# Conditioned pooling, attention and mixture-of-experts layer over eight 512-token blocks

A Trainium2 kernel in raw Bass, and a series of changes to it. Each change is traced through the code, then its result is given.

The kernel handles 4096 tokens as 8 blocks of 512, each engine running its own instruction stream and ordered against the others only by named semaphores. A prologue of 33 units rounds the expert weights into high and low parts and runs the attention steps of block 0. Each engine then loops over the blocks, and in unit `p` it does its share of expert pair `p` (unit 32 is the shared expert) together with attention step `p` of the following block. Attention shares banks `A0`, `A1` and `A2`; gate and up products alternate over `G` and `U`, and the down products accumulate in `Y` until the vector engine adds `x2` and writes `y`. Routing weights go through `cw_feat` to DRAM and come back broadcast into the four slots of `cwb`.

## The inputs

The reference program's inputs, by name, type and shape:

~~~text
x: float32 [128, 32, 128]
itok_B_0_2: int32 [128]
itok_B_0_63: int32 [128]
L0_cond_W1: float32 [128, 32]
L0_cond_b1: float32 [32]
L0_cond_v: float32 [32]
L0_attn_W_kv_down: float32 [128, 128]
L0_attn_W_k_up: float32 [128, 128]
L0_attn_W_v_up: float32 [128, 128]
L0_attn_W_q: float32 [128, 128]
L0_attn_W_q_rope: float32 [128, 32]
L0_attn_W_k_rope: float32 [128, 32]
L0_attn_W_o: float32 [128, 128]
L0_cond2_W: float32 [64, 128, 128]
L0_cond2_b: float32 [64, 128]
L0_ffn_gate_w: float32 [64, 128]
L0_ffn_gate_bias: float32 [64]
L0_ffn_We_gate: float32 [64, 128, 64]
L0_ffn_We_up: float32 [64, 128, 64]
L0_ffn_We_down: float32 [64, 64, 128]
L0_ffn_Ws_gate: float32 [128, 64]
L0_ffn_Ws_up: float32 [128, 64]
L0_ffn_Ws_down: float32 [64, 128]
~~~

## The kernel

This version passes the check below.

~~~python
import numpy as np
import concourse.bass as bass
from concourse import mybir
from concourse.alu_op_type import AluOpType as ALU
from contextlib import ExitStack
F32 = mybir.dt.float32
F32R = mybir.dt.float32r
I32 = mybir.dt.int32
ACT = mybir.ActivationFunctionType
AX = mybir.AxisListType.X
P = 128
D = 128
SEQ = 32
NSEQ = 128
HEADS, HD = 16, 8
ROPE = 32
TOK = 512
NBLK = NSEQ * SEQ // TOK
TILES = TOK // P
SPT = P // SEQ
SPB = TOK // SEQ
CATS = 64
E, F = 64, 64
GROUPS, PER_GROUP, TOP_GROUPS, TOP_K = 8, 8, 4, 8
ROUTE_SCALE = 2.5
NPAIR = E // 2
UNITS = NPAIR + 1
ATT_SCALE = 1.0 / float(np.sqrt(HD + ROPE))
MASKED = -1.0e30
HG = 4
NG = HEADS // HG
VC = HD + 1
W_COLS, W_TOTAL = {}, 0
for _n, _w in (("kv", D), ("q", D), ("k", D), ("v", D), ("o", D), ("qr", 2 * ROPE), ("kr", 2 * ROPE),
               ("w1", 32), ("gate", E)):
    W_COLS[_n] = (W_TOTAL, _w)
    W_TOTAL += _w
C_COLS, C_TOTAL = {}, 0
for _n, _w in (("ident", P), ("head_of_group", HG), ("group", NG), ("causal", SEQ), ("neg0", SEQ), ("neg1", SEQ),
               ("neg2", SEQ), ("count", 3), ("cos", SEQ), ("sin", SEQ), ("lower", GROUPS * GROUPS), ("index", 1)):
    C_COLS[_n] = (C_TOTAL, _w)
    C_TOTAL += _w
def shape_constants():
    c = np.zeros((P, C_TOTAL), np.float32)
    def col(name):
        a, w = C_COLS[name]
        return c[:, a:a + w]
    p = np.arange(P)
    j = (p % SEQ)[:, None]
    l = np.arange(SEQ)[None, :]
    col("ident")[:] = np.eye(P)
    col("head_of_group")[:] = (p % 32 // HD)[:, None] == np.arange(HG)
    col("group")[:] = (p // 32)[:, None] == np.arange(NG)
    col("causal")[:] = np.where(l <= j, 0.0, MASKED)
    for name, seen in (("neg0", l <= j), ("neg1", l >= j), ("neg2", l != j)):
        col(name)[:] = np.where(seen, 0.0, MASKED)
        col("count")[:, int(name[-1])] = seen.sum(1)
    inv = (1.0 / np.float32(10000.0) ** (np.arange(0, ROPE, 2, dtype=np.float32) / ROPE)).astype(np.float32)
    angle = np.outer(inv, np.arange(SEQ, dtype=np.float32)).astype(np.float32)
    half = p % ROPE % (ROPE // 2)
    col("cos")[:] = np.cos(angle)[half]
    col("sin")[:] = np.sin(angle)[half] * np.where(p % ROPE < ROPE // 2, -1.0, 1.0)[:, None]
    g = np.arange(GROUPS)
    col("lower")[:] = (g[None, :] < g[:, None]).reshape(1, -1)
    col("index")[:, 0] = p
    return c
def adaln_attention_moe(nc, x_tok, x_feat, prompt, cats, cond_w, cond_b, weights, consts, b1v, gate_bias,
                        we_gate, we_up, we_down, ws_gu, ws_down, out):
    ctx = ExitStack()
    with ctx:
        def sb(name, shape, dt=F32):
            return ctx.enter_context(nc.sbuf_tensor(name, shape, dt))
        def sem(name):
            return ctx.enter_context(nc.semaphore(name))
        w = sb("w", [P, W_TOTAL])
        c = sb("c", [P, C_TOTAL])
        W = {n: w[:, a:a + k] for n, (a, k) in W_COLS.items()}
        C = {n: c[:, a:a + k] for n, (a, k) in C_COLS.items()}
        wg_hi, wg_lo = sb("wg_hi", [P, UNITS, P], F32R), sb("wg_lo", [P, UNITS, P], F32R)
        wu_hi, wu_lo = sb("wu_hi", [P, UNITS, P], F32R), sb("wu_lo", [P, UNITS, P], F32R)
        wd_hi, wd_lo = sb("wd_hi", [P, UNITS, D], F32R), sb("wd_lo", [P, UNITS, D], F32R)
        bv = sb("bv", [32, 2])
        vrep = sb("vrep", [32, P])
        gbias = sb("gbias", [P, E])
        cat_bias = sb("cat_bias", [CATS, D])
        cat_row = sb("cat_row", [CATS, NSEQ], I32)
        onehot = sb("onehot", [CATS, NSEQ])
        pt_i = sb("pt_i", [P, NSEQ // SPT], I32)
        pt_f = sb("pt_f", [P, 4, NSEQ // SPT])
        neg = sb("neg", [P, NSEQ // SPT, SEQ])
        cnt = sb("cnt", [P, 2, NSEQ // SPT])
        xt = sb("xt", [P, TILES, D])
        xf = sb("xf", [P, TOK])
        s_t = sb("s_t", [P, TILES, HEADS * SEQ])
        th = s_t[0:32, 0, :]
        pool_p = s_t[:, 1, 0:TILES * SEQ].rearrange("p (t l) -> p t l", l=SEQ)
        pool_pt = sb("pool_pt", [P, TILES, SPT, SEQ])
        small = sb("small", [P, 16])
        h_feat = sb("h_feat", [P, TOK])
        ckv = sb("ckv", [P, TOK])
        q_grp = sb("q_grp", [P, NG, TOK])
        k_blk = sb("k_blk", [P, HG, TOK])
        wcat = k_blk[:, :, :].rearrange("p a b -> p (a b)").rearrange("p (s h) -> p s h", h=D)
        v_blk = sb("v_blk", [P, TILES, SPT, NG, HG * VC])
        pt_sb = sb("pt_sb", [P, 2, NG * P])
        rot = pt_sb[0:2 * ROPE]
        qk_rope = sb("qk_rope", [ROPE, 2, TOK])
        rope_mask = sb("rope_mask", [P, TILES, SEQ])
        head_max = sb("head_max", [P, TILES, HEADS])
        rden = sb("rden", [P, TILES, HEADS])
        att = ckv[:, :].rearrange("p (t h d) -> p t h d", t=TILES, h=HEADS)
        att_feat = h_feat
        x2_next = sb("x2_next", [P, TOK])
        c2 = sb("c2", [P, TOK])
        score = sb("score", [P, TILES, E])
        biased = sb("biased", [P, TILES, E])
        rt = sb("rt", [P, 3, TILES * E])
        best = sb("best", [P, TILES, 8])
        cw = sb("cw", [P, TILES, E])
        cw_feat = sb("cw_feat", [2 * E, TOK // 2])
        cat_reg = cat_row[0:1, :]
        c_hi, c_lo = sb("c_hi", [P, TOK], F32R), sb("c_lo", [P, TOK], F32R)
        x2 = sb("x2", [P, TOK])
        NCW = 4
        cwb = sb("cwb", [P, NCW, TOK])
        act_w = sb("act_w", [P, 2, TOK])
        hid = sb("hid", [P, 2, TOK])
        hid_hi, hid_lo = sb("hid_hi", [P, 2, TOK], F32R), sb("hid_lo", [P, 2, TOK], F32R)
        y = sb("y", [P, TOK])
        stage = cwb
        cw_dram = nc.dram_tensor("cw_scratch", [E, NSEQ * SEQ], F32).ap()
        def bank(name):
            return ctx.enter_context(nc.psum_tensor(name, [P, 512], F32))
        A0, A1, A2 = bank("A0"), bank("A1"), bank("A2")
        G = [bank("G0"), bank("G1")]
        U = [bank("U0"), bank("U1")]
        Y = bank("Y")
        S = {}
        for name in """consts_in small_in stage_in0 stage_in1 stage_in2 stage_in3 split_hi split_lo setup pe_x
                xt_in xf_in wcat_in cw_stored out_stored cwb_in0 cwb_in1 cwb_in2 cwb_in3
                hidden_ps tanh_done score_ps pool_sub pool_exp pool_prob pooled_ps h_ready ckv_ps q_ps ckv_ready q_ready
                rope_ps rope_ready k_ps k_ready v_ps v_ready rope_score_ps rope_mask_ready score_tile_ps biased_tile
                sub_tile prob_tile probT_ps probT_ready av_ps att_ready attT_ps attT_ready wo_ps x2_ready c2_ps c2_ready
                gate_ps tanh_gate cw_ready cwT_ps cwT_ready dve_chain
                c_hi_ready c_lo_ready x2_moved gate_done silu_done up_done weighted hid_ready hi_ready lo_ready
                down_done y_ready""".split():
            S[name] = sem(name)
        stage_in = [S[f"stage_in{i}"] for i in range(4)]
        cwb_in = [S[f"cwb_in{i}"] for i in range(4)]
        def wait(eng, name, value):
            if not (isinstance(value, int) and value <= 0):
                eng.wait_ge(S[name], value)
        NSPLIT = 24
        CHAIN_SETUP = 15
        CHAIN = 40
        block = ctx.enter_context(nc.Block())
        @block.sync
        def _(sp):
            sp.dma_start(w[:, :], weights).then_inc(S["consts_in"], 16)
            sp.dma_start(c[:, :], consts).then_inc(S["consts_in"], 16)
            for dst, src in ((bv[:, :], b1v), (gbias[:, :], gate_bias.to_broadcast([P, E])), (cat_bias[:, :], cond_b),
                             (cat_row[:, :], cats.to_broadcast([CATS, NSEQ])), (pt_i[:, :], prompt)):
                sp.dma_start(dst, src).then_inc(S["consts_in"], 16)
            def attention_loads(p, blk):
                if p == 0:
                    wait(sp, "pooled_ps", blk)
                    sp.dma_start(xt[:, :, :], x_tok[:, bass.ds(blk * TILES, TILES), :]).then_inc(S["xt_in"], 16)
                    wait(sp, "x2_ready", blk)
                    sp.dma_start(xf[:, :], x_feat[:, bass.ds(blk * TOK, TOK)]).then_inc(S["xf_in"], 16)
                if 18 <= p < 26:
                    for s in range(2 * (p - 18), 2 * (p - 18) + 2):
                        cat = sp.value_load(cat_reg[0:1, bass.ds(blk * SPB + s, 1)], min_val=0, max_val=CATS - 1)
                        if s == 0:
                            sp.wait_ge(S["score_tile_ps"], blk * TILES + TILES)
                        sp.dma_start(wcat[:, s, :], cond_w[bass.ds(cat * D, D), :]).then_inc(S["wcat_in"], 16)
                if p == 32:
                    sp.wait_ge(S["cwT_ready"], blk + 1)
                    dst = cw_dram[:, bass.ds(blk * TOK, TOK)].rearrange("e (u two n) -> e u two n", two=2, n=P)
                    for i in range(2):
                        sp.dma_start(dst[:, :, i, :], cw_feat[E * i:E * i + E, :].rearrange("e (u n) -> e u n", n=P))\
                            .then_inc(S["cw_stored"], 16)
            def cwb_load(p, b):
                src = cw_dram[2 * p:2 * p + 2, bass.ds(b * TOK, TOK)].unsqueeze(1).to_broadcast([2, F, TOK])
                sp.dma_start(cwb[:, p % NCW, :], src).then_inc(cwb_in[p % NCW], 16)
            sp.wait_ge(S["consts_in"], 16 * 7)
            for p in range(UNITS):
                if p < NSPLIT:
                    if p >= 4:
                        sp.wait_ge(S["split_lo"], p - 3)
                    src = (we_gate, we_up, we_down)[p // 8][:, bass.ts(p % 8, TOK)]
                    sp.dma_start(stage[:, p % 4, :], src).then_inc(stage_in[p % 4], 16)
                elif p == NSPLIT:
                    sp.wait_ge(S["split_lo"], p - 3)
                    sp.dma_start(stage[:, 0, 0:2 * F], ws_gu).then_inc(stage_in[0], 16)
                    sp.dma_start(stage[0:F, 0, 2 * F:2 * F + D], ws_down).then_inc(S["small_in"], 16)
                attention_loads(p, 0)
            def experts_loads(b, following):
                sp.wait_ge(S["cw_stored"], 32 * b + 32)
                for p in range(UNITS):
                    if p < NPAIR:
                        if p >= NCW:
                            sp.wait_ge(S["weighted"], b * NPAIR + p - NCW + 1)
                        elif p == 0:
                            wait(sp, "weighted", b * NPAIR)
                            if isinstance(b, int) and b == 0:
                                sp.wait_ge(S["split_lo"], NSPLIT + 1)
                        cwb_load(p, b)
                    if following is not None:
                        attention_loads(p, following)
            with sp.Fori(0, NBLK - 1) as b:
                sp.wait_ge(S["split_lo"], NSPLIT + 1)
                experts_loads(b, b + 1)
            experts_loads(NBLK - 1, None)
            sp.wait_ge(S["out_stored"], 16 * NBLK)
        @block.scalar
        def _(act):
            def attention_step(p, blk):
                if p == 0:
                    act.wait_ge(S["hidden_ps"], blk + 1)
                    nc.scalar.activation(th, A0[0:32, :], ACT.Tanh, bias=bv[:, 0:1]).then_inc(S["tanh_done"], 1)
                elif p == 4:
                    act.wait_ge(S["pool_sub"], blk + 1)
                    nc.scalar.activation(pool_p, pool_p, ACT.Exp).then_inc(S["pool_exp"], 1)
                elif p == 7:
                    act.wait_ge(S["pooled_ps"], blk + 1)
                    nc.scalar.copy(h_feat[:, :], A0[:, :]).then_inc(S["h_ready"], 1)
                elif p == 9:
                    act.wait_ge(S["ckv_ps"], blk + 1)
                    nc.scalar.copy(ckv[:, :], A1[:, :]).then_inc(S["ckv_ready"], 1)
                    act.wait_ge(S["q_ps"], blk + 1)
                    for g in range(NG):
                        last = nc.scalar.mul(q_grp[:, g, :], A2[:, :], C["group"][:, g:g + 1])
                    last.then_inc(S["q_ready"], 1)
                elif p == 11:
                    act.wait_ge(S["k_ps"], blk + 1)
                    for h in range(HG):
                        last = nc.scalar.mul(k_blk[:, h, :], A2[:, :], C["head_of_group"][:, h:h + 1])
                    last.then_inc(S["k_ready"], 1)
                elif p == 18:
                    for t in range(TILES):
                        act.wait_ge(S["sub_tile"], blk * TILES + t + 1)
                        nc.scalar.activation(s_t[:, t, :], s_t[:, t, :], ACT.Exp, scale=ATT_SCALE)\
                            .then_inc(S["prob_tile"], 1)
                elif 19 <= p < 23:
                    t = p - 19
                    act.wait_ge(S["probT_ps"], blk * TILES + t + 1)
                    if t >= 2:
                        act.wait_ge(S["av_ps"], blk * TILES + t - 1)
                    nc.scalar.copy(pt_sb[:, t % 2, :], A1[:, :]).then_inc(S["probT_ready"], 1)
                elif p == 24:
                    act.wait_ge(S["attT_ps"], blk + 1)
                    nc.scalar.copy(att_feat[:, :], A1[:, :]).then_inc(S["attT_ready"], 1)
                elif p == 26:
                    act.wait_ge(S["c2_ps"], blk + 1)
                    nc.scalar.copy(c2[:, :], A1[:, :]).then_inc(S["c2_ready"], 1)
                elif p == 27:
                    act.wait_ge(S["gate_ps"], blk + 1)
                    nc.scalar.activation(score[:, :, :].rearrange("p t e -> p (t e)"), A2[:, 0:TILES * E], ACT.Tanh,
                                         scale=0.5).then_inc(S["tanh_gate"], 1)
                elif p == 32:
                    act.wait_ge(S["cwT_ps"], blk + 1)
                    wait(act, "cw_stored", blk * 32)
                    nc.scalar.copy(cw_feat[:, :], A0[:, 0:TOK // 2]).then_inc(S["cwT_ready"], 1)
            def switch(blk):
                wait(act, "up_done", blk * UNITS)
                act.wait_ge(S["c2_ready"], blk + 1)
                nc.scalar.copy(c_hi[:, :], c2[:, :]).then_inc(S["c_hi_ready"], 1)
            act.wait_ge(S["consts_in"], 16 * 7)
            for p in range(UNITS):
                if p < NSPLIT:
                    act.wait_ge(stage_in[p % 4], 16 * (p // 4 + 1))
                    hi = (wg_hi, wu_hi, wd_hi)[p // 8]
                    nc.scalar.copy(hi[:, 4 * (p % 8):4 * (p % 8) + 4, :].rearrange("p a b -> p (a b)"),
                                   stage[:, p % 4, :]).then_inc(S["split_hi"], 1)
                elif p == NSPLIT:
                    act.wait_ge(stage_in[0], 16 * (NSPLIT // 4 + 1))
                    act.wait_ge(S["small_in"], 16)
                    nc.scalar.copy(wg_hi[:, NPAIR, 0:F], stage[:, 0, 0:F])
                    nc.scalar.copy(wu_hi[:, NPAIR, 0:F], stage[:, 0, F:2 * F])
                    nc.scalar.copy(wd_hi[0:F, NPAIR, :], stage[0:F, 0, 2 * F:2 * F + D]).then_inc(S["split_hi"], 1)
                attention_step(p, 0)
            switch(0)
            def experts(b, following):
                def rounded(p):
                    act.wait_ge(S["hid_ready"], b * UNITS + p + 1)
                    if p >= 2:
                        act.wait_ge(S["down_done"], b * UNITS + p - 1)
                    n = P if p < NPAIR else F
                    nc.scalar.copy(hid_hi[0:n, p % 2, :], hid[0:n, p % 2, :]).then_inc(S["hi_ready"], 1)
                for p in range(UNITS):
                    act.wait_ge(S["gate_done"], b * UNITS + p + 1)
                    if p < NPAIR:
                        nc.scalar.activation(G[p % 2][:, :], G[p % 2][:, :], ACT.Silu).then_inc(S["silu_done"], 1)
                    else:
                        act.wait_ge(S["hid_ready"], b * UNITS + p - 1)
                        nc.scalar.activation(act_w[0:F, p % 2, :], G[p % 2][0:F, :], ACT.Silu)\
                            .then_inc(S["silu_done"], 1)
                    if p >= 1:
                        rounded(p - 1)
                    if following is not None:
                        attention_step(p, following)
                rounded(UNITS - 1)
                if following is not None:
                    switch(following)
                act.wait_ge(S["y_ready"], b + 1)
                act.dma_start(out[:, bass.ds(b * TOK, TOK)], y[:, :]).then_inc(S["out_stored"], 16)
            with act.Fori(0, NBLK - 1) as b:
                experts(b, b + 1)
            experts(NBLK - 1, None)
        @block.gpsimd
        def _(pool):
            def attention_step(p, blk):
                if 14 <= p < 18:
                    t = p - 14
                    pool.wait_ge(S["biased_tile"], blk * TILES + t + 1)
                    s = s_t[:, t, :].rearrange("p (h k) -> p h k", k=SEQ)
                    nc.gpsimd.tensor_sub(s, s, head_max[:, t, :].unsqueeze(2).to_broadcast([P, HEADS, SEQ]))\
                        .then_inc(S["sub_tile"], 1)
            def switch(blk):
                wait(pool, "up_done", blk * UNITS)
                pool.wait_ge(S["c_hi_ready"], blk + 1)
                nc.gpsimd.tensor_sub(c_lo[:, :], c2[:, :], c_hi[:, :].bitcast(F32)).then_inc(S["c_lo_ready"], 1)
            pool.memset(pool_pt[:, :, :, :], 0.0)
            nc.gpsimd.memset(v_blk[:, :, :, :, :], 0.0).then_inc(S["setup"], 1)
            pool.wait_ge(S["setup"], 1)
            v_ones = v_blk[:, :, :, :, :].rearrange("p t s c m -> p (t s c) m")
            for r in range(HG):
                last = nc.gpsimd.memset(v_ones[32 * r:32 * r + 32, :, r * VC + HD:r * VC + VC], 1.0)
            last.then_inc(S["setup"], 1)
            pool.wait_ge(S["setup"], 2)
            for p in range(UNITS):
                if p <= NSPLIT:
                    pool.wait_ge(S["split_hi"], p + 1)
                if p < NSPLIT:
                    hi, lo = ((wg_hi, wg_lo), (wu_hi, wu_lo), (wd_hi, wd_lo))[p // 8]
                    hi, lo = (a[:, 4 * (p % 8):4 * (p % 8) + 4, :].rearrange("p a b -> p (a b)") for a in (hi, lo))
                    nc.gpsimd.tensor_sub(lo, stage[:, p % 4, :], hi.bitcast(F32)).then_inc(S["split_lo"], 1)
                elif p == NSPLIT:
                    nc.gpsimd.tensor_sub(wg_lo[:, NPAIR, 0:F], stage[:, 0, 0:F], wg_hi[:, NPAIR, 0:F].bitcast(F32))
                    nc.gpsimd.tensor_sub(wu_lo[:, NPAIR, 0:F], stage[:, 0, F:2 * F], wu_hi[:, NPAIR, 0:F].bitcast(F32))
                    nc.gpsimd.tensor_sub(wd_lo[0:F, NPAIR, :], stage[0:F, 0, 2 * F:2 * F + D],
                                         wd_hi[0:F, NPAIR, :].bitcast(F32)).then_inc(S["split_lo"], 1)
                attention_step(p, 0)
            switch(0)
            def experts(b, following):
                for p in range(UNITS):
                    pool.wait_ge(S["hi_ready"], b * UNITS + p + 1)
                    if p >= 2:
                        pool.wait_ge(S["down_done"], b * UNITS + p - 1)
                    n = P if p < NPAIR else F
                    nc.gpsimd.tensor_sub(hid_lo[0:n, p % 2, :], hid[0:n, p % 2, :],
                                         hid_hi[0:n, p % 2, :].bitcast(F32)).then_inc(S["lo_ready"], 1)
                    if following is not None:
                        attention_step(p, following)
                if following is not None:
                    switch(following)
            with pool.Fori(0, NBLK - 1) as b:
                experts(b, b + 1)
            experts(NBLK - 1, None)
        @block.vector
        def _(dve):
            steps = [0]
            def chain(ins, blk):
                steps[0] += 1
                ins.then_inc(S["dve_chain"], 1)
                dve.wait_ge(S["dve_chain"], CHAIN_SETUP + blk * CHAIN + steps[0])
            def attention_step(p, blk):
                if p == 0:
                    steps[0] = 0
                if p == 3:
                    dve.wait_ge(S["score_ps"], blk + 1)
                    for s in range(SPT):
                        q = slice(32 * s, 32 * s + 32)
                        sc = A1[q, :].rearrange("p (t s l) -> p t s l", t=TILES, s=SPT)[:, :, s, :]
                        last = nc.vector.tensor_add(pool_p[q], sc, neg[q, bass.ds(blk * TILES, TILES), :])
                    chain(last, blk)
                    chain(nc.vector.tensor_reduce(small[:, 0:TILES], pool_p, AX, ALU.max), blk)
                    nc.vector.tensor_sub(pool_p, pool_p, small[:, 0:TILES].unsqueeze(2).to_broadcast([P, TILES, SEQ]))\
                        .then_inc(S["pool_sub"], 1)
                elif p == 5:
                    dve.wait_ge(S["pool_exp"], blk + 1)
                    chain(nc.vector.tensor_reduce(small[:, 4:4 + TILES], pool_p, AX, ALU.add), blk)
                    chain(nc.vector.tensor_mul(small[:, 4:4 + TILES], small[:, 4:4 + TILES],
                                               cnt[:, 0, bass.ds(blk * TILES, TILES)]), blk)
                    chain(nc.vector.reciprocal(small[:, 8:8 + TILES], small[:, 4:4 + TILES]), blk)
                    chain(nc.vector.tensor_mul(pool_p, pool_p,
                                               small[:, 8:8 + TILES].unsqueeze(2).to_broadcast([P, TILES, SEQ])), blk)
                    for s in range(SPT):
                        q = slice(32 * s, 32 * s + 32)
                        last = nc.vector.transpose(pool_pt[q, :, s, :], pool_p[q])
                    last.then_inc(S["pool_prob"], 1)
                elif p == 10:
                    dve.wait_ge(S["rope_ps"], blk + 1)
                    for i, (ps, table) in enumerate(((A0, "cos"), (A1, "sin"))):
                        ins = nc.vector.tensor_mul(
                            rot[:, i, :].rearrange("p (s t) -> p s t", t=SEQ),
                            ps[0:2 * ROPE, :].rearrange("p (s t) -> p s t", t=SEQ),
                            C[table][0:2 * ROPE].unsqueeze(1).to_broadcast([2 * ROPE, SPB, SEQ]))
                    chain(ins, blk)
                    nc.vector.tensor_add(qk_rope[:, 0, :], rot[0:ROPE, 0, :], rot[0:ROPE, 1, :])
                    nc.vector.tensor_add(qk_rope[:, 1, :], rot[ROPE:2 * ROPE, 0, :], rot[ROPE:2 * ROPE, 1, :])\
                        .then_inc(S["rope_ready"], 1)
                elif p == 12:
                    dve.wait_ge(S["v_ps"], blk + 1)
                    for s in range(SPT):
                        for r in range(HG):
                            src = A0[32 * s:32 * s + 32, :].rearrange("p (t c r d) -> p t c r d", t=TILES, c=NG, r=HG)
                            dst = v_blk[32 * r:32 * r + 32, :, s, :, r * VC:r * VC + HD]
                            last = nc.vector.tensor_copy(dst, src[:, :, :, r, :])
                    last.then_inc(S["v_ready"], 1)
                elif p == 13:
                    dve.wait_ge(S["rope_score_ps"], blk + 1)
                    chain(nc.vector.tensor_add(rope_mask[:, :, :],
                                               A1[:, 0:TILES * SEQ].rearrange("p (t k) -> p t k", k=SEQ),
                                               C["causal"].unsqueeze(1).to_broadcast([P, TILES, SEQ])), blk)
                    dve.sem_inc(S["rope_mask_ready"], 1)
                elif 14 <= p < 18:
                    t = p - 14
                    ps = (A2, A0)[t % 2]
                    dve.wait_ge(S["score_tile_ps"], blk * TILES + t + 1)
                    s = s_t[:, t, :].rearrange("p (h k) -> p h k", k=SEQ)
                    chain(nc.vector.tensor_add(s, ps[:, :].rearrange("p (h k) -> p h k", k=SEQ),
                                               rope_mask[:, t, :].unsqueeze(1).to_broadcast([P, HEADS, SEQ])), blk)
                    nc.vector.tensor_reduce(head_max[:, t, :], s, AX, ALU.max).then_inc(S["biased_tile"], 1)
                elif 20 <= p < 24:
                    t = p - 20
                    ps = (A0, A2)[t % 2][:, 0:HEADS * VC].rearrange("p (h m) -> p h m", m=VC)
                    dve.wait_ge(S["av_ps"], blk * TILES + t + 1)
                    chain(nc.vector.reciprocal(rden[:, t, :], ps[:, :, HD]), blk)
                    nc.vector.tensor_mul(att[:, t, :, :], ps[:, :, 0:HD],
                                         rden[:, t, :].unsqueeze(2).to_broadcast([P, HEADS, HD])).then_inc(S["att_ready"], 1)
                elif p == 25:
                    dve.wait_ge(S["wo_ps"], blk + 1)
                    nc.vector.tensor_add(x2_next[:, :], A0[:, :], xf[:, :]).then_inc(S["x2_ready"], 1)
                elif p == 28:
                    routing_groups(blk)
                elif p == 29:
                    routing_experts(blk)
                elif p == 30:
                    for t in range(TILES):
                        last = nc.vector.max(best[:, t, :], biased[:, t, :])
                    chain(last, blk)
                elif p == 31:
                    routing_weights(blk)
                    assert steps[0] == CHAIN, steps[0]
            flat = biased[:, :, :].rearrange("p t (g e) -> p (t g) e", e=PER_GROUP)
            TG = TILES * GROUPS
            def scratch(i, a, n, width):
                return rt[:, i, a:a + n * width].rearrange("p (n w) -> p n w", w=width)
            def routing_groups(blk):
                dve.wait_ge(S["tanh_gate"], blk + 1)
                chain(nc.vector.tensor_scalar(score[:, :, :], score[:, :, :], 0.5, 0.5, ALU.mult, ALU.add), blk)
                chain(nc.vector.tensor_add(biased[:, :, :], score[:, :, :],
                                           gbias[:, :].unsqueeze(1).to_broadcast([P, TILES, E])), blk)
                v, width, low, at = flat, PER_GROUP // 2, None, 0
                while width:
                    a, b = v[:, :, 0:width], v[:, :, width:2 * width]
                    hi_o = scratch(0, at, TG, width)
                    lo_o = scratch(1, at, TG, width)
                    nc.vector.tensor_tensor(hi_o, a, b, ALU.max)
                    chain(nc.vector.tensor_tensor(lo_o, a, b, ALU.min), blk)
                    if low is not None:
                        other = scratch(2, 0, TG, width)
                        chain(nc.vector.tensor_tensor(other, low[:, :, 0:width], low[:, :, width:2 * width], ALU.max), blk)
                        chain(nc.vector.tensor_tensor(lo_o, lo_o, other, ALU.max), blk)
                    v, low = hi_o, lo_o
                    at += TG * width
                    width //= 2
                chain(nc.vector.tensor_add(best[:, :, :].rearrange("p t g -> p (t g)"), v[:, :, 0], low[:, :, 0]), blk)
            def routing_experts(blk):
                wide = [P, TILES, GROUPS, GROUPS]
                mine, others = best[:, :, :].unsqueeze(3).to_broadcast(wide), best[:, :, :].unsqueeze(2).to_broadcast(wide)
                above, ties = (rt[:, i, :].rearrange("p (t g o) -> p t g o", g=GROUPS, o=GROUPS) for i in (0, 1))
                nc.vector.tensor_tensor(above, others, mine, ALU.is_gt)
                chain(nc.vector.tensor_tensor(ties, others, mine, ALU.is_equal), blk)
                lower = C["lower"].unsqueeze(1).to_broadcast([P, TILES, GROUPS * GROUPS])
                tie_rows = rt[:, 1, :].rearrange("p (t n) -> p t n", n=GROUPS * GROUPS)
                chain(nc.vector.tensor_mul(tie_rows, tie_rows, lower), blk)
                chain(nc.vector.tensor_add(rt[:, 0, :], rt[:, 0, :], rt[:, 1, :]), blk)
                rank = rt[:, 2, 0:TG]
                chain(nc.vector.tensor_reduce(rank, rt[:, 0, :].rearrange("p (n o) -> p n o", o=GROUPS), AX, ALU.add), blk)
                chain(nc.vector.tensor_scalar(rank, rank, float(TOP_GROUPS), MASKED, ALU.is_ge, ALU.mult), blk)
                chain(nc.vector.tensor_add(flat, flat, rank.unsqueeze(2).to_broadcast([P, TG, PER_GROUP])), blk)
            def routing_weights(blk):
                rest = rt[:, 0, :].rearrange("p (t e) -> p t e", e=E)
                for t in range(TILES):
                    last = nc.vector.match_replace(rest[:, t, :], best[:, t, :], biased[:, t, :], -3.0e38)
                chain(last, blk)
                chain(nc.vector.tensor_tensor(rest, rest, biased[:, :, :], ALU.not_equal), blk)
                chain(nc.vector.tensor_mul(rest, rest, score[:, :, :]), blk)
                chain(nc.vector.tensor_reduce(small[:, 0:TILES], rest, AX, ALU.add), blk)
                chain(nc.vector.tensor_scalar_add(small[:, 0:TILES], small[:, 0:TILES], 1e-20), blk)
                chain(nc.vector.reciprocal(small[:, 4:4 + TILES], small[:, 0:TILES]), blk)
                chain(nc.vector.tensor_scalar_mul(small[:, 4:4 + TILES], small[:, 4:4 + TILES], ROUTE_SCALE), blk)
                nc.vector.tensor_mul(cw[:, :, :], rest, small[:, 4:4 + TILES].unsqueeze(2).to_broadcast([P, TILES, E]))\
                    .then_inc(S["cw_ready"], 1)
            def setup(ins):
                steps[0] += 1
                ins.then_inc(S["dve_chain"], 1)
                dve.wait_ge(S["dve_chain"], steps[0])
            dve.wait_ge(S["consts_in"], 16 * 7)
            setup(nc.vector.tensor_copy(pt_f[:, 0, :], pt_i[:, :]))
            setup(nc.vector.tensor_copy(onehot[:, :], cat_row[:, :]))
            setup(nc.vector.tensor_copy(vrep[:, :], bv[:, 1:2].to_broadcast([32, P])))
            setup(nc.vector.tensor_scalar(onehot[:, :], onehot[:, :], C["index"][0:CATS], None, ALU.is_equal))
            setup(nc.vector.tensor_scalar(pt_f[:, 1, :], pt_f[:, 0, :], 0.0, None, ALU.is_equal))
            setup(nc.vector.tensor_scalar(pt_f[:, 2, :], pt_f[:, 0, :], 1.0, None, ALU.is_equal))
            setup(nc.vector.tensor_add(pt_f[:, 3, :], pt_f[:, 1, :], pt_f[:, 2, :]))
            setup(nc.vector.tensor_scalar(pt_f[:, 3, :], pt_f[:, 3, :], -1.0, 1.0, ALU.mult, ALU.add))
            wide = [P, NSEQ // SPT, SEQ]
            tmp = s_t[:, 0:2, :].rearrange("p a (n l) -> p (a n) l", l=SEQ)
            for k in range(3):
                is_k = pt_f[:, 1 + k, :]
                mask = C[f"neg{k}"].unsqueeze(1).to_broadcast(wide)
                setup(nc.vector.tensor_mul(neg[:, :, :] if k == 0 else tmp, mask, is_k.unsqueeze(2).to_broadcast(wide)))
                if k:
                    nc.vector.tensor_add(neg[:, :, :], neg[:, :, :], tmp)
                    setup(nc.vector.scalar_tensor_tensor(cnt[:, k % 2, :], is_k, C["count"][:, k:k + 1],
                                                         cnt[:, (k + 1) % 2, :], ALU.mult, ALU.add))
                else:
                    setup(nc.vector.tensor_scalar(cnt[:, 0, :], is_k, C["count"][:, 0:1], None, ALU.mult))
            setup(nc.vector.tensor_copy(small[:, 0:1], small[:, 0:1]) if False else nc.vector.memset(small[:, :], 0.0))
            assert steps[0] == CHAIN_SETUP, steps[0]
            dve.wait_ge(S["setup"], 2)
            for p in range(UNITS):
                attention_step(p, 0)
            dve.wait_ge(S["x2_ready"], 1)
            nc.vector.tensor_copy(x2[:, :], x2_next[:, :]).then_inc(S["x2_moved"], 1)
            def experts(b, following):
                for p in range(UNITS):
                    dve.wait_ge(S["silu_done"], b * UNITS + p + 1)
                    if p < NPAIR:
                        dve.wait_ge(cwb_in[p % NCW], b * (16 * NPAIR // NCW) + 16 * (p // NCW + 1))
                        nc.vector.tensor_mul(act_w[:, p % 2, :], G[p % 2][:, :], cwb[:, p % NCW, :])\
                            .then_inc(S["weighted"], 1)
                    n = P if p < NPAIR else F
                    dve.wait_ge(S["up_done"], b * UNITS + p + 1)
                    if p < NPAIR:
                        dve.wait_ge(S["weighted"], b * NPAIR + p + 1)
                    if p >= 2:
                        dve.wait_ge(S["lo_ready"], b * UNITS + p - 1)
                    nc.vector.tensor_mul(hid[0:n, p % 2, :], act_w[0:n, p % 2, :], U[p % 2][0:n, :])\
                        .then_inc(S["hid_ready"], 1)
                    if following is not None:
                        attention_step(p, following)
                dve.wait_ge(S["down_done"], b * UNITS + UNITS)
                wait(dve, "out_stored", b * 16)
                dve.wait_ge(S["x2_moved"], b + 1)
                nc.vector.tensor_add(y[:, :], Y[:, :], x2[:, :]).then_inc(S["y_ready"], 1)
                if following is not None:
                    dve.wait_ge(S["x2_ready"], b + 2)
                    dve.wait_ge(S["y_ready"], b + 1)
                    nc.vector.tensor_copy(x2[:, :], x2_next[:, :]).then_inc(S["x2_moved"], 1)
            with dve.Fori(0, NBLK - 1) as b:
                experts(b, b + 1)
            experts(NBLK - 1, None)
        @block.tensor
        def _(pe):
            def mm(dst, lhsT, rhs, **k):
                k.setdefault("start", True)
                k.setdefault("stop", True)
                return nc.tensor.matmul(dst, lhsT, rhs, **k)
            def attention_step(p, blk):
                if p == 0:
                    pe.wait_ge(S["xf_in"], blk * 16 + 16)
                    wait(pe, "cwT_ready", blk)
                    mm(A0[0:32, :], W["w1"], xf[:, :]).then_inc(S["hidden_ps"], 1)
                elif p == 2:
                    pe.wait_ge(S["tanh_done"], blk + 1)
                    mm(A1[:, :], vrep[:, :], th).then_inc(S["score_ps"], 1)
                elif p == 6:
                    pe.wait_ge(S["xt_in"], blk * 16 + 16)
                    pe.wait_ge(S["pool_prob"], blk + 1)
                    for t in range(TILES):
                        last = mm(A0[:, bass.ts(t, P)], xt[:, t, :], pool_pt[:, t, :, :].rearrange("p s j -> p (s j)"))
                    last.then_inc(S["pooled_ps"], 1)
                elif p == 8:
                    pe.wait_ge(S["h_ready"], blk + 1)
                    mm(A1[:, :], W["kv"], h_feat[:, :]).then_inc(S["ckv_ps"], 1)
                    mm(A2[:, :], W["q"], h_feat[:, :]).then_inc(S["q_ps"], 1)
                elif p == 10:
                    pe.wait_ge(S["ckv_ready"], blk + 1)
                    for ps, half in ((A0, slice(0, ROPE)), (A1, slice(ROPE, 2 * ROPE))):
                        mm(ps[0:ROPE, :], W["qr"][:, half], h_feat[:, :])
                        last = mm(ps[ROPE:2 * ROPE, :], W["kr"][:, half], ckv[:, :])
                    last.then_inc(S["rope_ps"], 1)
                    pe.wait_ge(S["q_ready"], blk + 1)
                    mm(A2[:, :], W["k"], ckv[:, :]).then_inc(S["k_ps"], 1)
                elif p == 12:
                    pe.wait_ge(S["rope_ready"], blk + 1)
                    for t in range(TILES):
                        last = mm(A0[:, bass.ts(t, P)], ckv[:, bass.ts(t, P)], W["v"])
                    last.then_inc(S["v_ps"], 1)
                    for s in range(SPB):
                        t, r = divmod(s, SPT)
                        last = mm(A1[32 * r:32 * r + 32, bass.ts(t, SEQ)], qk_rope[:, 0, bass.ts(s, SEQ)],
                                  qk_rope[:, 1, bass.ts(s, SEQ)])
                    last.then_inc(S["rope_score_ps"], 1)
                elif 14 <= p < 18:
                    t = p - 14
                    ps = (A2, A0)[t % 2]
                    if t == 0:
                        pe.wait_ge(S["k_ready"], blk + 1)
                    elif t == 1:
                        pe.wait_ge(S["v_ready"], blk + 1)
                    else:
                        pe.wait_ge(S["biased_tile"], blk * TILES + t - 1)
                    for g in range(NG):
                        for r in range(SPT):
                            tok = bass.ts(t * SPT + r, SEQ)
                            last = mm(ps[32 * r:32 * r + 32, bass.ts(g, P)], q_grp[:, g, tok], k_blk[:, :, tok])
                    last.then_inc(S["score_tile_ps"], 1)
                if 19 <= p < 23:
                    t = p - 19
                    pe.wait_ge(S["prob_tile"], blk * TILES + t + 1)
                    if t == 0:
                        pe.wait_ge(S["rope_mask_ready"], blk + 1)
                    else:
                        pe.wait_ge(S["probT_ready"], blk * TILES + t)
                    for g in range(NG):
                        last = nc.tensor.transpose(A1[:, bass.ts(g, P)], s_t[:, t, bass.ts(g, P)], C["ident"])
                    last.then_inc(S["probT_ps"], 1)
                if 20 <= p < 24:
                    t = p - 20
                    pe.wait_ge(S["probT_ready"], blk * TILES + t + 1)
                    if t >= 2:
                        pe.wait_ge(S["att_ready"], blk * TILES + t - 1)
                    else:
                        pe.wait_ge(S["biased_tile"], blk * TILES + TILES)
                    ps = (A0, A2)[t % 2]
                    for g in range(NG):
                        for r in range(SPT):
                            last = mm(ps[32 * r:32 * r + 32, bass.ts(g, HG * VC)],
                                      pt_sb[:, t % 2, g * P + 32 * r:g * P + 32 * r + 32], v_blk[:, t, r, g, :])
                    last.then_inc(S["av_ps"], 1)
                elif p == 24:
                    pe.wait_ge(S["att_ready"], blk * TILES + TILES)
                    for t in range(TILES):
                        last = nc.tensor.transpose(A1[:, bass.ts(t, P)], att[:, t, :, :].rearrange("p h d -> p (h d)"),
                                                   C["ident"])
                    last.then_inc(S["attT_ps"], 1)
                elif p == 25:
                    pe.wait_ge(S["attT_ready"], blk + 1)
                    mm(A0[:, :], W["o"], att_feat[:, :]).then_inc(S["wo_ps"], 1)
                elif p == 26:
                    hot = onehot[:, bass.ds(blk * SPB, SPB)].unsqueeze(2).to_broadcast([CATS, SPB, SEQ])
                    mm(A1[:, :], cat_bias[:, :], hot, stop=False)
                    pe.wait_ge(S["x2_ready"], blk + 1)
                    pe.wait_ge(S["wcat_in"], blk * (16 * SPB) + 16 * SPB)
                    for s in range(SPB):
                        tok = bass.ts(s, SEQ)
                        last = mm(A1[:, tok], wcat[:, s, :], x2_next[:, tok], start=False, stop=(s == SPB - 1))
                    last.then_inc(S["c2_ps"], 1)
                elif p == 27:
                    pe.wait_ge(S["c2_ready"], blk + 1)
                    for t in range(TILES):
                        last = mm(A2[:, bass.ts(t, E)], c2[:, bass.ts(t, P)], W["gate"])
                    last.then_inc(S["gate_ps"], 1)
                elif p == 32:
                    pe.wait_ge(S["cw_ready"], blk + 1)
                    for t in range(0, TILES, 2):
                        last = nc.tensor.transpose(A0[:, bass.ts(t // 2, P)], cw[:, t:t + 2, :].rearrange("p t e -> p (t e)"),
                                                   C["ident"])
                    last.then_inc(S["cwT_ps"], 1)
            pe.wait_ge(S["consts_in"], 16 * 7)
            pe.wait_ge(S["dve_chain"], CHAIN_SETUP)
            pe.wait_ge(S["setup"], 2)
            for p in range(UNITS):
                attention_step(p, 0)
            pe.wait_ge(S["split_lo"], NSPLIT + 1)
            def three(dst, w_hi, w_lo, m_hi, m_lo, first, final):
                mm(dst, w_hi, m_hi, start=first, stop=False)
                mm(dst, w_lo, m_hi, start=False, stop=False)
                return mm(dst, w_hi, m_lo, start=False, stop=final)
            def experts(b, following):
                pe.wait_ge(S["c_lo_ready"], b + 1)
                def down(p):
                    n = P if p < NPAIR else F
                    pe.wait_ge(S["lo_ready"], b * UNITS + p + 1)
                    if p == 0:
                        wait(pe, "y_ready", b)
                    three(Y[:, :], wd_hi[0:n, p, :], wd_lo[0:n, p, :], hid_hi[0:n, p % 2, :], hid_lo[0:n, p % 2, :],
                          p == 0, p == UNITS - 1).then_inc(S["down_done"], 1)
                for p in range(UNITS):
                    m = P if p < NPAIR else F
                    if p >= 2:
                        pe.wait_ge(S["weighted"], b * NPAIR + p - 1)
                    three(G[p % 2][0:m, :], wg_hi[:, p, 0:m], wg_lo[:, p, 0:m], c_hi[:, :], c_lo[:, :], True, True)\
                        .then_inc(S["gate_done"], 1)
                    if p >= 2:
                        pe.wait_ge(S["hid_ready"], b * UNITS + p - 1)
                    three(U[p % 2][0:m, :], wu_hi[:, p, 0:m], wu_lo[:, p, 0:m], c_hi[:, :], c_lo[:, :], True, True)\
                        .then_inc(S["up_done"], 1)
                    if p >= 2:
                        down(p - 2)
                    if following is not None:
                        attention_step(p, following)
                down(UNITS - 2)
                down(UNITS - 1)
            with pe.Fori(0, NBLK - 1) as b:
                experts(b, b + 1)
            experts(NBLK - 1, None)
def kernel(x, itok_B_0_2, itok_B_0_63, L0_cond_W1, L0_cond_b1, L0_cond_v, L0_attn_W_kv_down, L0_attn_W_k_up,
           L0_attn_W_v_up, L0_attn_W_q, L0_attn_W_q_rope, L0_attn_W_k_rope, L0_attn_W_o, L0_cond2_W, L0_cond2_b,
           L0_ffn_gate_w, L0_ffn_gate_bias, L0_ffn_We_gate, L0_ffn_We_up, L0_ffn_We_down, L0_ffn_Ws_gate,
           L0_ffn_Ws_up, L0_ffn_Ws_down):
    import concourse.bacc as bacc
    from concourse.bass_utils import run_bass_kernel_spmd
    def swapped(a):
        a = np.asarray(a)
        return np.concatenate([a, a[:, ROPE // 2:], a[:, :ROPE // 2]], 1)
    def experts_in(a):
        return np.ascontiguousarray(np.transpose(np.asarray(a), (1, 0, 2)).reshape(D, E * F))
    tokens = np.asarray(x).reshape(NSEQ * SEQ, D)
    arrays = {
        "x_tok": tokens.reshape(NBLK * TILES, P, D).transpose(1, 0, 2),
        "x_feat": tokens.T,
        "prompt": np.repeat(np.asarray(itok_B_0_2).reshape(NSEQ // SPT, SPT).T, SEQ, axis=0),
        "cats": np.asarray(itok_B_0_63).reshape(1, NSEQ),
        "cond_w": np.asarray(L0_cond2_W).reshape(CATS * D, D),
        "cond_b": np.asarray(L0_cond2_b),
        "weights": np.concatenate([np.asarray(a) for a in (
            L0_attn_W_kv_down, L0_attn_W_q, L0_attn_W_k_up, L0_attn_W_v_up, L0_attn_W_o, swapped(L0_attn_W_q_rope),
            swapped(L0_attn_W_k_rope), L0_cond_W1, np.asarray(L0_ffn_gate_w).T)], 1),
        "consts": shape_constants(),
        "b1v": np.stack([np.asarray(L0_cond_b1), np.asarray(L0_cond_v)], 1),
        "gate_bias": np.asarray(L0_ffn_gate_bias).reshape(1, E),
        "we_gate": experts_in(L0_ffn_We_gate),
        "we_up": experts_in(L0_ffn_We_up),
        "we_down": np.asarray(L0_ffn_We_down).reshape(NPAIR, 2 * F, D).transpose(1, 0, 2).reshape(2 * F, NPAIR * D),
        "ws_gu": np.concatenate([np.asarray(L0_ffn_Ws_gate), np.asarray(L0_ffn_Ws_up)], 1),
        "ws_down": np.asarray(L0_ffn_Ws_down),
    }
    nc = bacc.Bacc("TRN2", target_bir_lowering=False, num_devices=1)
    feeds, args = {}, []
    for name, a in arrays.items():
        a = np.ascontiguousarray(a)
        feeds[f"in_{name}"] = a
        args.append(nc.dram_tensor(f"in_{name}", a.shape, mybir.dt.from_np(a.dtype), kind="ExternalInput").ap())
    result = nc.dram_tensor("out_feat", (D, NSEQ * SEQ), F32, kind="ExternalOutput").ap()
    adaln_attention_moe(nc, *args, result)
    got = run_bass_kernel_spmd(nc, [feeds], core_ids=[0]).results[0]["out_feat"]
    return np.ascontiguousarray(got.T.reshape(NSEQ, SEQ, D))
~~~

## The check

Each version is built for the chip and then run in the instruction-level simulator with its race detector on. The run must end, and the outputs must be finite and agree with the reference within bounds. A version can fail by a data race (a PSUM bank conflict among them), a semaphore race, a deadlock, NaN or inf, wrong values, a read of memory that it has not written, or a refusal by the build. The simulator fills memory that was never written with NaN and refuses most reads of bytes that still belong to an earlier tile.

## Change 1, to the kernel above

~~~diff
--- before.py
+++ after.py
@@ -137,13 +137,13 @@
         Y = bank("Y")
         S = {}
         for name in """consts_in small_in stage_in0 stage_in1 stage_in2 stage_in3 split_hi split_lo setup pe_x
-                xt_in xf_in wcat_in cw_stored out_stored cwb_in0 cwb_in1 cwb_in2 cwb_in3
+                xt_in xf_in wcat_in cw_stored y_free cwb_in0 cwb_in1 cwb_in2 cwb_in3
                 hidden_ps tanh_done score_ps pool_sub pool_exp pool_prob pooled_ps h_ready ckv_ps q_ps ckv_ready q_ready
                 rope_ps rope_ready k_ps k_ready v_ps v_ready rope_score_ps rope_mask_ready score_tile_ps biased_tile
                 sub_tile prob_tile probT_ps probT_ready av_ps att_ready attT_ps attT_ready wo_ps x2_ready c2_ps c2_ready
                 gate_ps tanh_gate cw_ready cwT_ps cwT_ready dve_chain
                 c_hi_ready c_lo_ready x2_moved gate_done silu_done up_done weighted hid_ready hi_ready lo_ready
-                down_done y_ready""".split():
+                down_done y_ready sum_free""".split():
             S[name] = sem(name)
         stage_in = [S[f"stage_in{i}"] for i in range(4)]
         cwb_in = [S[f"cwb_in{i}"] for i in range(4)]
@@ -195,23 +195,19 @@
                     sp.dma_start(stage[0:F, 0, 2 * F:2 * F + D], ws_down).then_inc(S["small_in"], 16)
                 attention_loads(p, 0)
             def experts_loads(b, following):
-                sp.wait_ge(S["cw_stored"], 32 * b + 32)
                 for p in range(UNITS):
                     if p < NPAIR:
-                        if p >= NCW:
-                            sp.wait_ge(S["weighted"], b * NPAIR + p - NCW + 1)
-                        elif p == 0:
-                            wait(sp, "weighted", b * NPAIR)
-                            if isinstance(b, int) and b == 0:
-                                sp.wait_ge(S["split_lo"], NSPLIT + 1)
+                        sp.wait_ge(S["weighted"], (b + 1) * NPAIR + max(0, p - NCW + 1))
+                        if p == 0:
+                            sp.wait_ge(S["cw_stored"], (b + 1) * 32)
                         cwb_load(p, b)
                     if following is not None:
                         attention_loads(p, following)
+            sp.wait_ge(S["split_lo"], NSPLIT + 1)
             with sp.Fori(0, NBLK - 1) as b:
-                sp.wait_ge(S["split_lo"], NSPLIT + 1)
                 experts_loads(b, b + 1)
             experts_loads(NBLK - 1, None)
-            sp.wait_ge(S["out_stored"], 16 * NBLK)
+            sp.wait_ge(S["y_free"], 16 * NBLK + 16)
         @block.scalar
         def _(act):
             def attention_step(p, blk):
@@ -265,6 +261,7 @@
                 wait(act, "up_done", blk * UNITS)
                 act.wait_ge(S["c2_ready"], blk + 1)
                 nc.scalar.copy(c_hi[:, :], c2[:, :]).then_inc(S["c_hi_ready"], 1)
+            act.sem_inc(S["y_free"], 16)
             act.wait_ge(S["consts_in"], 16 * 7)
             for p in range(UNITS):
                 if p < NSPLIT:
@@ -303,7 +300,7 @@
                 if following is not None:
                     switch(following)
                 act.wait_ge(S["y_ready"], b + 1)
-                act.dma_start(out[:, bass.ds(b * TOK, TOK)], y[:, :]).then_inc(S["out_stored"], 16)
+                act.dma_start(out[:, bass.ds(b * TOK, TOK)], y[:, :]).then_inc(S["y_free"], 16)
             with act.Fori(0, NBLK - 1) as b:
                 experts(b, b + 1)
             experts(NBLK - 1, None)
@@ -498,6 +495,7 @@
                 steps[0] += 1
                 ins.then_inc(S["dve_chain"], 1)
                 dve.wait_ge(S["dve_chain"], steps[0])
+            dve.sem_inc(S["weighted"], NPAIR)
             dve.wait_ge(S["consts_in"], 16 * 7)
             setup(nc.vector.tensor_copy(pt_f[:, 0, :], pt_i[:, :]))
             setup(nc.vector.tensor_copy(onehot[:, :], cat_row[:, :]))
@@ -536,7 +534,7 @@
                     n = P if p < NPAIR else F
                     dve.wait_ge(S["up_done"], b * UNITS + p + 1)
                     if p < NPAIR:
-                        dve.wait_ge(S["weighted"], b * NPAIR + p + 1)
+                        dve.wait_ge(S["weighted"], (b + 1) * NPAIR + p + 1)
                     if p >= 2:
                         dve.wait_ge(S["lo_ready"], b * UNITS + p - 1)
                     nc.vector.tensor_mul(hid[0:n, p % 2, :], act_w[0:n, p % 2, :], U[p % 2][0:n, :])\
@@ -544,12 +542,13 @@
                     if following is not None:
                         attention_step(p, following)
                 dve.wait_ge(S["down_done"], b * UNITS + UNITS)
-                wait(dve, "out_stored", b * 16)
+                dve.wait_ge(S["y_free"], b * 16 + 16)
                 dve.wait_ge(S["x2_moved"], b + 1)
                 nc.vector.tensor_add(y[:, :], Y[:, :], x2[:, :]).then_inc(S["y_ready"], 1)
+                dve.wait_ge(S["y_ready"], b + 1)
+                dve.sem_inc(S["sum_free"], 1)
                 if following is not None:
                     dve.wait_ge(S["x2_ready"], b + 2)
-                    dve.wait_ge(S["y_ready"], b + 1)
                     nc.vector.tensor_copy(x2[:, :], x2_next[:, :]).then_inc(S["x2_moved"], 1)
             with dve.Fori(0, NBLK - 1) as b:
                 experts(b, b + 1)
@@ -668,6 +667,7 @@
             for p in range(UNITS):
                 attention_step(p, 0)
             pe.wait_ge(S["split_lo"], NSPLIT + 1)
+            pe.sem_inc(S["sum_free"], 1)
             def three(dst, w_hi, w_lo, m_hi, m_lo, first, final):
                 mm(dst, w_hi, m_hi, start=first, stop=False)
                 mm(dst, w_lo, m_hi, start=False, stop=False)
@@ -678,13 +678,13 @@
                     n = P if p < NPAIR else F
                     pe.wait_ge(S["lo_ready"], b * UNITS + p + 1)
                     if p == 0:
-                        wait(pe, "y_ready", b)
+                        pe.wait_ge(S["sum_free"], b + 1)
                     three(Y[:, :], wd_hi[0:n, p, :], wd_lo[0:n, p, :], hid_hi[0:n, p % 2, :], hid_lo[0:n, p % 2, :],
                           p == 0, p == UNITS - 1).then_inc(S["down_done"], 1)
                 for p in range(UNITS):
                     m = P if p < NPAIR else F
                     if p >= 2:
-                        pe.wait_ge(S["weighted"], b * NPAIR + p - 1)
+                        pe.wait_ge(S["weighted"], (b + 1) * NPAIR + p - 1)
                     three(G[p % 2][0:m, :], wg_hi[:, p, 0:m], wg_lo[:, p, 0:m], c_hi[:, :], c_lo[:, :], True, True)\
                         .then_inc(S["gate_done"], 1)
                     if p >= 2:
~~~

This gives `weighted`, `y_free` (formerly `out_stored`) and a new `sum_free` an initial credit, so that first-block waits take the same form as later ones. Two things are to be checked: whether every wait on `weighted` and `y_free` counts its credit exactly once, and whether `sum_free` keeps `down(0)` from overwriting `Y` before the vector engine has read the previous block's sum.

`dve.sem_inc(S["weighted"], NPAIR)` adds 32 before any product, and all three engines' waits on `weighted` gain exactly 32: `(b + 1) * NPAIR + max(0, p - NCW + 1)` on sync, `+ p + 1` on vector, `+ p - 1` on tensor. Loads 0 to 3 of block 0 need 32, the credit; load 4 needs 33, the first product. `y_free` starts with 16. Block `b` writes `y` at `b * 16 + 16`, the credit plus `b` whole stores, and only one store is in flight at a time. The closing wait is 144, and 16 plus 8 stores of 16 is 144.

`sum_free` gets 1 from the tensor engine before its expert loop, so `down(0)` of block 0 passes. Block 1 needs 2, hence the vector engine's first increment. That `sem_inc` stands after `dve.wait_ge(S["y_ready"], b + 1)`, and `y_ready` is attached to the addition reading `Y`. The Trainium skill, "PSUM — Partial Sum Buffer", says such an attached increment fires on completion, so `Y` has been read when its next accumulation starts.

Verdict: it passes the check.

Result: the version passed the check.

## Change 2, on top of change 1

~~~diff
--- before.py
+++ after.py
@@ -667,7 +667,6 @@
             for p in range(UNITS):
                 attention_step(p, 0)
             pe.wait_ge(S["split_lo"], NSPLIT + 1)
-            pe.sem_inc(S["sum_free"], 1)
             def three(dst, w_hi, w_lo, m_hi, m_lo, first, final):
                 mm(dst, w_hi, m_hi, start=first, stop=False)
                 mm(dst, w_lo, m_hi, start=False, stop=False)
~~~

This removes the tensor engine's single `sem_inc` on `sum_free` ahead of its expert loop and leaves every wait as it was. Two things are to be checked: whether the `sum_free` wait of `b + 1` in `down(0)` can be met in the first block, and whether the vector engine's remaining increment still separates its read of `Y` from the next block's first matmul.

The only increment left on `sum_free` is `dve.sem_inc(S["sum_free"], 1)`, at the end of a block behind the waits for `down_done` and `y_ready`. In block 0 the tensor engine issues gate and up of units 0, 1 and 2, then calls `down(0)`, whose `pe.wait_ge(S["sum_free"], b + 1)` asks for 1 while the count is 0.

`gate_done` stands at 3. The scalar engine finishes units 0 to 2 and waits at unit 3 for `gate_done` 4, which the tensor engine issues only after `down(0)`. `silu_done` therefore stands at 3, and the vector engine waits at unit 3 for 4. Its increment of `sum_free` lies beyond its 33 units and a `down_done` of 33, of which none has been counted. Tensor waits for vector, vector for scalar, scalar for tensor.

The remaining increment still follows the completed read of `Y`, so it separates read and overwrite. Without the opening count, block `b`'s wait demands `b + 1` sums, its own included, which it cannot supply before its first matmul into `Y`.

Verdict: it deadlocks.

Result: the version deadlocked.

~~~text
DeadlockException: Deadlock detected!
simulate(): machine quiescent with 12 timeline(s) still parked — deadlock:
  Core 0: DVE waits for ACT, ACT waits for PE, PE waits for DVE.
  The program has branches, so an instruction said to be still to come may never run.
  Core 0: DVE is stuck at I-2253 (EventSemaphore, just before kernel.py:532): silu_done (Sem163) is 3 and must be >= 4. ACT I-1187 (Activation, kernel.py:290) adds 1 on each pass of its loop, and ACT is stuck in that loop at I-1207; 65 more instructions would add to it.
  Core 0: ACT is stuck at I-1207 (Activation, kernel.py:290): gate_done (Sem162) is 3 and must be >= 4. PE I-3355 (Matmult, kernel.py:561) adds 1 on each pass of its loop, and PE is stuck in that loop at I-3390; 65 more instructions would add to it.
[cut]
~~~

## Change 3, on top of change 1

~~~diff
--- before.py
+++ after.py
@@ -261,7 +261,6 @@
                 wait(act, "up_done", blk * UNITS)
                 act.wait_ge(S["c2_ready"], blk + 1)
                 nc.scalar.copy(c_hi[:, :], c2[:, :]).then_inc(S["c_hi_ready"], 1)
-            act.sem_inc(S["y_free"], 16)
             act.wait_ge(S["consts_in"], 16 * 7)
             for p in range(UNITS):
                 if p < NSPLIT:
~~~

This removes the scalar engine's opening `sem_inc` of 16 on `y_free`, leaving the output DMAs as that semaphore's only increments. Two things are to be checked: whether the sync engine's closing wait for `16 * NBLK + 16` equals a total that `y_free` reaches, and whether the vector engine's `y_free` wait before writing `y` can be met in the first block.

`y_free` is now raised only by the output DMA, `.then_inc(S["y_free"], 16)`, once in each of 8 blocks. The total is 128, while the sync engine's closing wait asks for `16 * NBLK + 16`, which is 144. That wait cannot be met, but it stands after all expert loads, so the vector engine's wait is reached first.

In block 0 all 33 down products finish, and the vector engine passes `down_done` 33. It then reaches `dve.wait_ge(S["y_free"], b * 16 + 16)`, which needs 16 while the count is 0. In the version it starts from, the scalar engine's opening 16 covered this wait.

The first 16 would now come from block 0's store. The scalar engine issues it behind `act.wait_ge(S["y_ready"], b + 1)`, with `y_ready` at 0. `y_ready` is raised by the `tensor_add` into `y`, the vector engine's instruction right after the `y_free` and `x2_moved` waits. Vector waits for the store, the store waits for the addition, and the addition stands behind the vector engine's wait.

Verdict: it deadlocks.

Result: the version deadlocked.

~~~text
DeadlockException: Deadlock detected!
simulate(): machine quiescent with 12 timeline(s) still parked — deadlock:
  Core 0: DVE waits for ACT, ACT waits for DVE.
  The program has branches, so an instruction said to be still to come may never run.
  Core 0: DVE is stuck at I-2859 (EventSemaphore, just before kernel.py:546): y_free (Sem114) is 0 and must be >= 16. ACT I-1484 (DMACopy, kernel.py:302) would add 16, but comes 1 instruction after I-4672, where ACT is stuck; 1 more instruction would add to it.
  Core 0: ACT is stuck at I-4672 (FusedRegOps, just before kernel.py:302): y_ready (Sem170) is 0 and must be >= 1. DVE I-2860 (TensorTensor, kernel.py:546) would add 1, but comes 1 instruction after I-2859, where DVE is stuck; 1 more instruction would add to it.
[cut]
~~~

## Change 4, to the kernel above

~~~diff
--- before.py
+++ after.py
@@ -639,10 +639,10 @@
                         last = nc.tensor.transpose(A1[:, bass.ts(t, P)], att[:, t, :, :].rearrange("p h d -> p (h d)"),
                                                    C["ident"])
                     last.then_inc(S["attT_ps"], 1)
-                elif p == 25:
+                elif p == 26:
                     pe.wait_ge(S["attT_ready"], blk + 1)
                     mm(A0[:, :], W["o"], att_feat[:, :]).then_inc(S["wo_ps"], 1)
-                elif p == 26:
+                elif p == 27:
                     hot = onehot[:, bass.ds(blk * SPB, SPB)].unsqueeze(2).to_broadcast([CATS, SPB, SEQ])
                     mm(A1[:, :], cat_bias[:, :], hot, stop=False)
                     pe.wait_ge(S["x2_ready"], blk + 1)
@@ -651,16 +651,15 @@
                         tok = bass.ts(s, SEQ)
                         last = mm(A1[:, tok], wcat[:, s, :], x2_next[:, tok], start=False, stop=(s == SPB - 1))
                     last.then_inc(S["c2_ps"], 1)
-                elif p == 27:
+                elif p == 28:
                     pe.wait_ge(S["c2_ready"], blk + 1)
                     for t in range(TILES):
                         last = mm(A2[:, bass.ts(t, E)], c2[:, bass.ts(t, P)], W["gate"])
                     last.then_inc(S["gate_ps"], 1)
                 elif p == 32:
                     pe.wait_ge(S["cw_ready"], blk + 1)
-                    for t in range(0, TILES, 2):
-                        last = nc.tensor.transpose(A0[:, bass.ts(t // 2, P)], cw[:, t:t + 2, :].rearrange("p t e -> p (t e)"),
-                                                   C["ident"])
+                    for t in range(TILES):
+                        last = nc.tensor.transpose(A0[0:E, bass.ts(t, P)], cw[:, t, :], C["ident"])
                     last.then_inc(S["cwT_ps"], 1)
             pe.wait_ge(S["consts_in"], 16 * 7)
             pe.wait_ge(S["dve_chain"], CHAIN_SETUP)
~~~

On the tensor engine this issues the `wo_ps`, `c2_ps` and `gate_ps` matmuls one unit later and transposes `cw` one tile at a time into `A0[0:E, :]`. Two things are to be checked: whether the scalar and vector engines' waits at their unchanged units form no cycle with the later matmuls, and whether the transposes fill `A0[:, 0:TOK // 2]` in the layout that the `cw_feat` copy and stores expect.

The vector engine at unit 25 waits for `wo_ps`, now issued at tensor unit 26. To get there the tensor engine needs `weighted` and `hid_ready` through unit 24 and `lo_ready` of unit 24. The vector products ahead of attention step 25, the scalar engine's `rounded(24)` in its unit 25 and the GPSIMD subtraction behind it supply them. The scalar waits at 26 and 27 likewise sit behind that engine's `silu_done` and `rounded` work, which carries the tensor engine to units 27 and 28. No cycle arises.

The new transposes write tile `t` to partitions 0 to 63, columns `128 * t` onward. The scalar copy still takes `A0[:, 0:TOK // 2]`, and the stores send rows 0 to 63 to tiles 0 and 2 and rows 64 to 127 to tiles 1 and 3. Tile 1's weights thus land as tile 2's. Rows 64 to 127 still hold the `W["o"]` product: the Trainium skill, "PSUM — Partial Sum Buffer", says `first_mm` clears bits, not data. Columns 256 to 511, which hold tiles 2 and 3, lie outside that copy.

Of each block's 512 tokens, 384 are combined with wrong expert weights.

Verdict: it gives wrong values.

Result: the version gave wrong values.

~~~text
output 0 (128, 32, 128): relative error 1.028e-01 (under 2e-2 is asked for); farthest at (6, 0, 124): 4.535126209259033 for 1.2017995119094849
~~~
